# A change to a kernel

A Trainium2 kernel in raw Bass for eight cores. Each change is traced through the code before it is run; then its result is given, and at the end why.

## The inputs

From the reference program:

~~~python
kernel_name = 'mk_seq_postln_d1_jaxref_1024_d87385'
def setup_inputs(seed: int = 0):
    np.random.seed(seed)
    _w = jnp.asarray
    def _L0_attn_setup():
        import jax, jax.numpy as jnp
        import numpy as np
        SEQ_LEN = 2048
        DIM_EMB = 1024
        DIM_K = 1024
        DIM_V = 1024
        BATCH = 4
        key = jax.random.key(seed)
        kx, kq, kk, kv, ko = jax.random.split(key, 5)
        s = DIM_EMB ** (-0.5)
        return {'x': jax.random.normal(kx, (BATCH, SEQ_LEN, DIM_EMB), dtype=jnp.float32), 'Wq': jax.random.normal(kq, (DIM_EMB, DIM_K), dtype=jnp.float32) * s, 'Wk': jax.random.normal(kk, (DIM_EMB, DIM_K), dtype=jnp.float32) * s, 'Wv': jax.random.normal(kv, (DIM_EMB, DIM_V), dtype=jnp.float32) * s, 'Wo': jax.random.normal(ko, (DIM_V, DIM_V), dtype=jnp.float32) * DIM_V ** (-0.5)}
    _L0_attn_in = _L0_attn_setup()
    def _L0_ffn_setup():
        import jax, jax.numpy as jnp
        import numpy as np
        DIM = 1024
        HIDDEN = 3072
        SCALE = 1.0 / 127.0
        def _dequant(w_int, dtype):
            return w_int.astype(dtype) * jnp.asarray(SCALE, dtype)
        key = jax.random.key(seed)
        k_x, k_g, k_u, k_d = jax.random.split(key, 4)
        x = jax.random.normal(k_x, (4, 2048, DIM), dtype=jnp.float32)
        w_gate = jax.random.randint(k_g, (HIDDEN, DIM), -127, 128, dtype=jnp.int32)
        w_up = jax.random.randint(k_u, (HIDDEN, DIM), -127, 128, dtype=jnp.int32)
        w_down = jax.random.randint(k_d, (DIM, HIDDEN), -127, 128, dtype=jnp.int32)
        return {'x': x, 'w_gate': w_gate, 'w_up': w_up, 'w_down': w_down}
    _L0_ffn_in = _L0_ffn_setup()
    _d = {
        "L0_attn_x": _L0_attn_in["x"],
        "L0_attn_Wq": _L0_attn_in["Wq"],
        "L0_attn_Wk": _L0_attn_in["Wk"],
        "L0_attn_Wv": _L0_attn_in["Wv"],
        "L0_attn_Wo": _L0_attn_in["Wo"],
        "L0_ffn_w_gate": _L0_ffn_in["w_gate"],
        "L0_ffn_w_up": _L0_ffn_in["w_up"],
        "L0_ffn_w_down": _L0_ffn_in["w_down"],
    }
    _x0 = _d["L0_attn_x"]
    _d["L0_attn_x"] = jax.random.normal(jax.random.fold_in(jax.random.key(seed), 1), (16, 2048, 1024), dtype=_x0.dtype)
    del _x0
    return _d
~~~

## The kernel

This version passes the check below.

~~~python
import numpy as np
import concourse.bass as bass
import concourse.mybir as mybir
from concourse.bass_utils import run_bass_kernel_spmd
F32 = mybir.dt.float32
BF16 = mybir.dt.bfloat16
I32 = mybir.dt.int32
AF = mybir.ActivationFunctionType
ALU = mybir.AluOpType
AX = mybir.AxisListType
P = 128
S = 2048
D = 1024
H = 3072
NT = S // P
ND = D // P
NH = H // P
NG = NT // 4
SEQ_PER_CORE = 2
N_CORES = 8
NU = SEQ_PER_CORE * NT
NB = SEQ_PER_CORE * NG
INV_SQRT_DK = 1.0 / 32.0
DEQ = 1.0 / 127.0
EPS = 1e-5
KB = 1024
NXR = 3
NXT = 6
NV = 18
NE = 3
LAG = 2
NTP = 4
NHP = NH // 2
NBLK = NU // 2
ITS = ([(0, 0), (0, 1), (1, 0), (1, 1), (2, 0), (2, 1), (0, 2), (0, 3), (1, 2), (1, 3), (2, 2), (2, 3)]
       + [(hp, tp) for hp in range(3, NHP) for tp in range(NTP)])
NIT = len(ITS)
G_MM = 14
G_DVE = 12
G_ACT = 6
D_MM = 7
D_DVE = 8
LEAD = 10
def q_index(G, m):
    return m if G == 0 else step_index(4 * (G - 1) + m // 2) + m % 2
def step_index(u):
    return 8 + 4 * min(u, NU - 4) + 2 * max(u - (NU - 4), 0)
def v_index(u, h):
    return step_index(u) + (2 if u < NU - 4 else 0) + h
def build_program():
    nc = bass.Bass("TRN2", target_bir_lowering=False)
    x_d = nc.dram_tensor("x", [SEQ_PER_CORE, S, D], F32, kind="ExternalInput")
    xt_d = nc.dram_tensor("xt", [SEQ_PER_CORE, NG, P, ND, 512], F32, kind="ExternalInput")
    wqt_d = nc.dram_tensor("wqt", [2, 4, P, 2, 512], F32, kind="ExternalInput")
    wkt_d = nc.dram_tensor("wkt", [2, 4, P, 2, 512], F32, kind="ExternalInput")
    wvt_d = nc.dram_tensor("wvt", [2, 4, P, 2, 512], F32, kind="ExternalInput")
    wo_d = nc.dram_tensor("wo", [2, 4, P, 2, 512], F32, kind="ExternalInput")
    wgu_d = nc.dram_tensor("wgu", [NH, P, 2, ND, P], I32, kind="ExternalInput")
    wdt_d = nc.dram_tensor("wdt", [12, P, 4, 512], I32, kind="ExternalInput")
    out_d = nc.dram_tensor("out", [SEQ_PER_CORE, S, D], F32, kind="ExternalOutput")
    y_dram = nc.dram_tensor("ydram", [SEQ_PER_CORE * S, D], F32, kind="Internal")
    ybf_dram = nc.dram_tensor("ybf", [SEQ_PER_CORE * S, D], BF16, kind="Internal")
    wdx_dram = nc.dram_tensor("wdx", [12, P, 7, 512], BF16, kind="Internal")
    h_dram = nc.dram_tensor("hdram", [NBLK, P, NH, 256], BF16, kind="Internal")
    PS = nc.alloc_psum_tensor("PS", [P, 4096], F32)
    avail = nc.sbuf_bytes_remaining - 1024
    backing = nc.alloc_sbuf_tensor("backing", [P, avail], mybir.dt.uint8)
    base = nc.lookup_mloc(backing).addr
    def at(name, off, shape, dtype):
        return nc.alloc_sbuf_tensor_at(name, list(shape), dtype, offset=base + off)
    def bank(k, width=512):
        return PS[:, k * 512:k * 512 + width]
    maskb = at("maskb", 256, [P, P], BF16)
    nmax = at("nmax", 512, [P, 4], F32)
    rs = at("rs", 544, [P, 4], F32)
    ri = at("ri", 576, [P, 4], F32)
    mhalf = at("mhalf", 608, [P, 1], F32)
    stats = at("stats", 640, [P, 2, 2, 6], F32)
    mv = at("mv", 736, [P, 2, 2], F32)
    ve = at("ve", 768, [P, 2], F32)
    rstd = at("rstd", 800, [P, 2], F32)
    shift = at("shift", 832, [P, 2], F32)
    std = at("std", 864, [P, 2], F32)
    epsb = at("epsb", 896, [P, 1], F32)
    xr = [at(f"xr{i}", 2 * KB + 4 * KB * i, [P, D], F32) for i in range(NXR)]
    R = 14 * KB
    A = at("A", R, [P, ND, D], BF16)
    B = at("B", R + 16 * KB, [P, ND, D], BF16)
    wq = [at(f"wq{i}", R + 32 * KB + 8 * KB * i, [P, ND, 512], BF16) for i in range(2)]
    wk = [at(f"wk{i}", R + 130 * KB + 8 * KB * i, [P, ND, 512], BF16) for i in range(2)]
    wv = [at(f"wv{i}", R + 96 * KB + 8 * KB * i, [P, ND, 512], BF16) for i in range(2)]
    wo = [at(f"wo{i}", R + 112 * KB + 8 * KB * i, [P, ND, 512], BF16) for i in range(2)]
    xT = [at(f"xT{i}", R + 48 * KB + 8 * KB * i, [P, ND, 512], BF16) for i in range(NXT)]
    qT = [at(f"qT{i}", R + 32 * KB + 8 * KB * i, [P, ND, 512], BF16) for i in range(2)]
    V = [at(f"v{i}", R + (96 + 2 * i) * KB, [P, D], BF16) for i in range(NV)]
    E = [at(f"E{i}", o * KB, [P, S], BF16) for i, o in enumerate((146, 150, 154))]
    ET = [at(f"ET{i}", o * KB, [P, NT, P], BF16) for i, o in enumerate((158, 162, 166))]
    WA = [at(f"wa{i}", o * KB, [P, 2, ND, P], BF16) for i, o in enumerate((14, 28, 150))]
    WB = [at(f"wb{i}", o * KB, [P, 2, ND, P], BF16) for i, o in enumerate((18, 32, 162))]
    WS = [[at(f"ws{i}{j}", (o + 2 * j) * KB, [P, 2, 4, P], BF16) for j in range(3)]
          for i, o in enumerate((22, 36, 70))]
    ra = [at(f"ra{i}", o * KB, [P, ND, 512], BF16) for i, o in enumerate((170, 78, 198, 94))]
    rb = [at(f"rb{i}", o * KB, [P, ND, 512], BF16) for i, o in enumerate((178, 86, 102, 122))]
    ys = [[at(f"ys{i}{j}", o * KB, [P, 4, 512], BF16) for j, o in enumerate(of)]
          for i, of in enumerate(((186, 190, 194), (46, 50, 138), (110, 114, 118), (130, 134, 142)))]
    tmp = [at(f"tmp{i}", o * KB, [P, 512], F32) for i, o in enumerate([42, 44, 158, 160, *range(54, 70, 2)])]
    Tg, Cg, Tu, Cu, s12, s21 = [tmp[2 * i:2 * i + 2] for i in range(6)]
    wst = at("wst", 70 * KB, [P, 7, 512], BF16)
    hst = [at(f"hst{i}", o * KB, [P, 4, 2, 256], BF16) for i, o in enumerate((146, 154, 166))]
    def wd_comp(name, of):
        return [at(f"{name}{i}", o * KB, [P, 4, 512], BF16) for i, o in enumerate(of)]
    wd12 = wd_comp("wd12", (150, 162, 70))
    wd21 = wd_comp("wd21", (74, 28, 32))
    wds0 = wd_comp("wds0", (36, 182, 186))
    wd22 = wd_comp("wd22", (190, 194, 78))
    wd11 = wd_comp("wd11", (82, 86, 90))
    wds21 = wd_comp("wds21", (46, 50, 138))
    wds12 = wd_comp("wds12", (198, 202, 102))
    wd_all = (wd12, wd21, wds0, wd22, wd11, wds21, wds12)
    wd_place = (1, 2, 6, 3, 0, 5, 4)
    hb = [at(f"hb{i}", o * KB, [P, NH, 256], BF16) for i, o in enumerate((170, 110, 54))]
    hs = [[at(f"hs{i}{j}", o * KB, [P, 12, P], BF16) for j, o in enumerate(of)]
          for i, of in enumerate(((10, 106, 122), (134, 142, 146), (66, 125, 128)))]
    dT = [at(f"dT{i}", (42 + 2 * i) * KB, [P, 512], F32) for i in range(2)]
    xd = [at(f"xd{i}", o * KB, [P, D], F32) for i, o in enumerate((2, 6, 14, 18))]
    def sem(name):
        return nc.alloc_semaphore(name=name)
    wq_in = [[sem(f"wq_in{a}{i}") for i in range(4)] for a in range(2)]
    wk_in = [[sem(f"wk_in{a}{i}") for i in range(4)] for a in range(2)]
    wv_in = [[sem(f"wv_in{a}{i}") for i in range(4)] for a in range(2)]
    wo_in = [[sem(f"wo_in{a}{i}") for i in range(4)] for a in range(2)]
    xt_in = [sem(f"xt_in{i}") for i in range(NXT)]
    w_in = [sem(f"w_in{i}") for i in range(3)]
    wd_in = [[sem(f"wd_in{i}{n}") for n in range(3)] for i in range(7)]
    wst_in = sem("wst_in")
    wst_out = sem("wst_out")
    xr_in = [sem(f"xr_in{i}") for i in range(NXR)]
    yt_in = [sem(f"yt_in{i}") for i in range(NTP)]
    xd_in = [sem(f"xd_in{i}") for i in range(4)]
    hb_in = [sem(f"hb_in{i}") for i in range(3)]
    h_out = [sem(f"h_out{i}") for i in range(3)]
    et_in = [sem(f"et_in{i}") for i in range(NE)]
    y_out = [sem(f"y_out{i}") for i in range(NXR)]
    yb_out = [sem(f"yb_out{i}") for i in range(NXR)]
    o_out = [sem(f"o_out{i}") for i in range(4)]
    o_last = sem("o_last")
    pe_wp = sem("pe_wp")
    pe_proj = sem("pe_proj")
    pe_sc = sem("pe_sc")
    pe_att = sem("pe_att")
    pe_gu = sem("pe_gu")
    pe_dn = sem("pe_dn")
    act_wp = sem("act_wp")
    act_proj = sem("act_proj")
    act_exp = sem("act_exp")
    act_g = sem("act_g")
    act_d = sem("act_d")
    act_nrm = sem("act_nrm")
    act_std = sem("act_std")
    dve_wp = sem("dve_wp")
    dve_mask = sem("dve_mask")
    dve_nmax = sem("dve_nmax")
    dve_ri = sem("dve_ri")
    dve_res = sem("dve_res")
    dve_d = sem("dve_d")
    dve_st = sem("dve_st")
    dve_mv = sem("dve_mv")
    dve_nrm = sem("dve_nrm")
    dve_g = sem("dve_g")
    dve_w = sem("dve_w")
    dve_ws = sem("dve_ws")
    dve_yc = sem("dve_yc")
    dve_hs = sem("dve_hs")
    pool_const = sem("pool_const")
    pool_w = sem("pool_w")
    pool_yc = sem("pool_yc")
    dve_rstd = sem("dve_rstd")
    dve_shift = sem("dve_shift")
    dve_last = sem("dve_last")
    pool_ve = sem("pool_ve")
    pool_rstd = sem("pool_rstd")
    def w_buf(hp):
        return hp if hp < 3 else (hp + 1) % 2
    def w_loads(hp):
        return 32 * (1 if hp <= 2 else (hp + 1) // 2 if hp % 2 else hp // 2)
    def y_stores(u):
        return 16 * (u // NXR + 1)
    def h_stores(it, sl):
        return 16 * ((it - sl) // 3 + 1)
    def pe_program(e):
        for p in range(2):
            lw, rw = (wq, wk) if p == 0 else (wv, wo)
            l_in, r_in = (wq_in, wk_in) if p == 0 else (wv_in, wo_in)
            for quad in range(4):
                a, b = divmod(quad, 2)
                first = (4 * p + quad) % 2 * 4
                for kc in range(ND):
                    if quad < 3 and kc % 2 == 0:
                        e.wait_ge(l_in[a][kc // 2], 16)
                        e.wait_ge(r_in[b][kc // 2], 16)
                    for i in range(4):
                        if kc == 0 and 4 * p + quad >= 2:
                            done = 2 * (4 * p + quad - 2) + i // 2 + 1
                            e.wait_ge(dve_wp if i % 2 else act_wp, done)
                        mm = e.matmul(bank(first + i), lw[a][:, kc, i * P:(i + 1) * P], rw[b][:, kc, :],
                                      start=kc == 0, stop=kc == ND - 1)
                        if kc == ND - 1:
                            mm.then_inc(pe_wp, 1)
        def project_q(G, m):
            n = q_index(G, m)
            if m == 0:
                e.wait_ge(xt_in[G % NXT], 16 * (G // NXT + 1))
            if n == 0:
                e.wait_ge(act_wp, 16)
                e.wait_ge(dve_wp, 16)
            if n >= 2:
                e.wait_ge(act_proj, n - 1)
            for dc in range(ND):
                mm = e.matmul(bank(4 + (n + 1) % 2), A[:, dc, m * P:(m + 1) * P], xT[G % NXT][:, dc, :],
                              start=dc == 0, stop=dc == ND - 1)
            mm.then_inc(pe_proj, 1)
        def project_v(u):
            c = (u % 4) * P
            for h in range(2):
                n = v_index(u, h)
                e.wait_ge(act_proj, n - 1)
                for dc in range(ND):
                    mm = e.matmul(bank(4 + (n + 1) % 2), xT[(u // 4) % NXT][:, dc, c:c + P],
                                  B[:, dc, h * 512:(h + 1) * 512], start=dc == 0, stop=dc == ND - 1)
                mm.then_inc(pe_proj, 1)
        def scores(u):
            s, t = divmod(u, NT)
            g, j = divmod(t, 4)
            q = qT[(u // 4) % 2]
            e.wait_ge(act_proj, q_index(u // 4, ND - 1) + 1)
            if u > 0:
                e.wait_ge(act_exp, u)
            for c in range(g + 1):
                w = 512 if c < g else (j + 1) * P
                for dc in range(ND):
                    mm = e.matmul(bank(c, w), q[:, dc, j * P:(j + 1) * P], xT[(4 * s + c) % NXT][:, dc, 0:w],
                                  start=dc == 0, stop=dc == ND - 1)
            mm.then_inc(pe_sc, 1)
        def attend(u):
            s, t = divmod(u, NT)
            e.wait_ge(et_in[u % NE], 16 * (u // NE + 1))
            e.wait_ge(act_proj, v_index(u, 1) + 1)
            if u == NU - 2:
                e.wait_ge(act_proj, v_index(NU - 1, 1) + 1)
            elif u == NU - 1:
                e.wait_ge(dve_res, NU - 2)
            elif u > 0:
                e.wait_ge(dve_res, u)
            b0 = 4 if u == NU - 2 else 6
            for h in range(2):
                for k in range(t + 1):
                    mm = e.matmul(bank(b0 + h), ET[u % NE][:, k, :], V[(s * NT + k) % NV][:, h * 512:(h + 1) * 512],
                                  start=k == 0, stop=k == t)
            mm.then_inc(pe_att, 1)
        for m in range(ND):
            project_q(0, m)
        for u in range(NU):
            if u // 4 + 1 < NB:
                project_q(u // 4 + 1, 2 * (u % 4))
                project_q(u // 4 + 1, 2 * (u % 4) + 1)
            project_v(u)
            scores(u)
            if u >= LAG:
                attend(u - LAG)
        for u in range(NU - LAG, NU):
            attend(u)
        def gate_up(it):
            hp, tp = ITS[it]
            b = w_buf(hp)
            bk = [bank((6 * it + j) % 8) for j in range(6)]
            gp, gq, up, uq, gr, ur = bk
            M = it * G_DVE
            def product(out, w, y, start):
                for dc in range(4):
                    mm = e.matmul(out, w[:, dc, :], y[:, dc, :], start=start and dc == 0, stop=dc == 3,
                                  skip_group_check=not start)
                mm.then_inc(pe_gu, 1)
            def w_ready(n):
                if tp == 0 and hp < 3:
                    e.wait_ge(pool_w, 5 * hp + n)
                elif tp == 0:
                    e.wait_ge(dve_w, 5 * (hp - 3) + n)
            if tp == 0:
                e.wait_ge(w_in[b], w_loads(hp))
            if hp == 0:
                if tp < 2:
                    e.wait_ge(dve_yc, tp + 1)
                else:
                    e.wait_ge(pool_yc, tp - 1)
            if it == 0:
                e.wait_ge(act_exp, NU)
                e.wait_ge(act_proj, v_index(NU - 1, 1) + 1)
            if it == 1:
                e.wait_ge(dve_res, NU)
            if it >= 2:
                e.wait_ge(dve_g, M - 2 * G_DVE + 10)
            product(gp, WA[b][:, 0, 0:4], rb[tp][:, 0:4], True)
            if it >= 2:
                e.wait_ge(dve_g, M - 2 * G_DVE + 12)
            product(gq, WB[b][:, 0, 4:8], ra[tp][:, 4:8], True)
            if it >= 1:
                e.wait_ge(dve_g, M - G_DVE + 7)
            product(up, WA[b][:, 1, 0:4], rb[tp][:, 0:4], True)
            if it >= 1:
                e.wait_ge(dve_g, M - G_DVE + 8)
            product(uq, WB[b][:, 1, 4:8], ra[tp][:, 4:8], True)
            if it == 0:
                e.wait_ge(dve_res, NU - 1)
            if it >= 1:
                e.wait_ge(dve_g, M - G_DVE + 9)
            w_ready(1)
            product(gr, WS[b][0][:, 0], ys[tp][0], True)
            if it >= 1:
                e.wait_ge(dve_g, M - G_DVE + 11)
            product(ur, WS[b][0][:, 1], ys[tp][0], True)
            e.wait_ge(act_g, it * G_ACT + 1)
            w_ready(2)
            product(gp, WS[b][2][:, 0], rb[tp][:, 4:8], False)
            e.wait_ge(dve_g, M + 1)
            w_ready(3)
            product(gq, WS[b][1][:, 0], ra[tp][:, 0:4], False)
            e.wait_ge(act_g, it * G_ACT + 2)
            product(up, WS[b][2][:, 1], rb[tp][:, 4:8], False)
            e.wait_ge(dve_g, M + 2)
            product(uq, WS[b][1][:, 1], ra[tp][:, 0:4], False)
            e.wait_ge(act_g, it * G_ACT + 3)
            w_ready(4)
            product(gp, WA[b][:, 0, 4:8], ys[tp][2], False)
            e.wait_ge(act_g, it * G_ACT + 4)
            w_ready(5)
            product(gq, WB[b][:, 0, 0:4], ys[tp][1], False)
            e.wait_ge(dve_g, M + 5)
            product(up, WA[b][:, 1, 4:8], ys[tp][2], False)
            e.wait_ge(dve_g, M + 6)
            product(uq, WB[b][:, 1, 0:4], ys[tp][1], False)
        def down(blk):
            p, q, r = [bank(3 * (blk % 2) + j) for j in range(3)]
            h, (h0, h1, h2) = hb[blk % 3], hs[blk % 3]
            M = blk * D_DVE
            def product(out, a, w, start):
                for hc in range(12):
                    if blk == 0 and hc % 4 == 0:
                        e.wait_ge(wd_in[wd_all.index(w)][hc // 4], 16)
                    mm = e.matmul(out, a[:, hc, :], w[hc // 4][:, hc % 4, :],
                                  start=start and hc == 0, stop=hc == 11,
                                  skip_group_check=not start)
                mm.then_inc(pe_dn, 1)
            e.wait_ge(hb_in[blk % 3], 16 * (blk // 3 + 1))
            if blk == 0:
                e.wait_ge(dve_g, (NIT - 2) * G_DVE + 10)
            elif blk == 1:
                e.wait_ge(dve_g, (NIT - 1) * G_DVE + 11)
            else:
                e.wait_ge(dve_d, M - 2 * D_DVE + 7)
            product(p, h[:, 0:12, 0:P], wd12, True)
            if blk == 0:
                e.wait_ge(dve_g, (NIT - 2) * G_DVE + 12)
            elif blk >= 2:
                e.wait_ge(dve_d, M - 2 * D_DVE + 8)
            product(q, h[:, 12:24, P:256], wd21, True)
            if blk == 0:
                e.wait_ge(dve_g, (NIT - 1) * G_DVE + 7)
            e.wait_ge(dve_hs, 5 * blk + 1)
            product(r, h0, wds0, True)
            e.wait_ge(act_d, blk + 1)
            e.wait_ge(dve_hs, 5 * blk + 2)
            product(p, h1, wd22, False)
            e.wait_ge(dve_d, M + 1)
            e.wait_ge(dve_hs, 5 * blk + 3)
            product(q, h2, wd11, False)
            e.wait_ge(dve_d, M + 5)
            e.wait_ge(dve_hs, 5 * blk + 4)
            product(p, h[:, 12:24, 0:P], wds21, False)
            e.wait_ge(dve_d, M + 6)
            e.wait_ge(dve_hs, 5 * blk + 5)
            product(q, h[:, 0:12, P:256], wds12, False)
        for it in range(NIT):
            gate_up(it)
        for blk in range(NBLK):
            down(blk)
    def act_program(e):
        for p in range(2):
            dst = A if p == 0 else B
            for quad in range(4):
                a, b = divmod(quad, 2)
                for i in (0, 2):
                    k = 4 * (4 * p + quad) + i
                    e.wait_ge(pe_wp, k + 1)
                    e.activation(dst[:, a * 4 + i, b * 512:(b + 1) * 512], bank(k % 8), AF.Copy,
                                 scale=INV_SQRT_DK if p == 0 else 1.0).then_inc(act_wp, 1)
        def evict(n, dst):
            e.wait_ge(pe_proj, n + 1)
            e.copy(dst, bank(4 + (n + 1) % 2)).then_inc(act_proj, 1)
        for m in range(ND):
            evict(q_index(0, m), qT[0][:, m, :])
        for u in range(NU):
            G = u // 4 + 1
            if G < NB:
                for m in (2 * (u % 4), 2 * (u % 4) + 1):
                    evict(q_index(G, m), qT[G % 2][:, m, :])
            for h in range(2):
                evict(v_index(u, h), V[u % NV][:, h * 512:(h + 1) * 512])
            es = u % NE
            w = (u % NT + 1) * P
            e.wait_ge(dve_nmax, u + 1)
            if u >= NE:
                e.wait_ge(et_in[es], 16 * (u // NE))
            e.activation(E[es][:, 0:w], PS[:, 0:w], AF.Exp, bias=nmax[:, u % 4:u % 4 + 1], scale=1.0,
                         accum_out=rs[:, u % 4:u % 4 + 1]).then_inc(act_exp, 1)
        for it in range(NIT):
            k = it % 2
            gp, gq, up, uq, gr, ur = [bank((6 * it + j) % 8) for j in range(6)]
            M = it * G_MM
            e.wait_ge(pe_gu, M + 1)
            e.copy(Tg[k][:], gp).then_inc(act_g, 1)
            e.wait_ge(pe_gu, M + 3)
            if it >= 2:
                e.wait_ge(dve_g, (it - 1) * G_DVE)
            e.copy(Tu[k][:], up).then_inc(act_g, 1)
            e.wait_ge(pe_gu, M + 7)
            e.activation(s12[k][:], gp, AF.Silu, scale=DEQ).then_inc(act_g, 1)
            e.wait_ge(pe_gu, M + 8)
            e.activation(s21[k][:], gq, AF.Silu, scale=DEQ).then_inc(act_g, 1)
            e.wait_ge(dve_g, it * G_DVE + 7)
            e.activation(gr, Cg[k][:], AF.Silu, scale=DEQ).then_inc(act_g, 1)
            e.wait_ge(dve_g, it * G_DVE + 8)
            e.activation(ur, Tg[k][:], AF.Silu, scale=DEQ).then_inc(act_g, 1)
        for blk in range(NBLK):
            e.wait_ge(pe_dn, blk * D_MM + 1)
            if blk >= 2:
                e.wait_ge(dve_d, (blk - 2) * D_DVE + 4)
            e.copy(dT[blk % 2][:], bank(3 * (blk % 2))).then_inc(act_d, 1)
            for v in (2 * blk, 2 * blk + 1):
                r = xd[v % 4]
                e.wait_ge(dve_mv, NU + v + 1)
                e.activation(std[:, v % 2:v % 2 + 1], mv[:, v % 2, 1:2], AF.Sqrt, bias=epsb[:],
                             scale=1.0).then_inc(act_std, 1)
                e.wait_ge(dve_shift, v + 1)
                w = 512 if v == NU - 1 else D
                e.activation(r[:, 0:w], r[:, 0:w], AF.Identity, bias=shift[:, v % 2:v % 2 + 1],
                             scale=rstd[:, v % 2:v % 2 + 1]).then_inc(act_nrm, 1)
    def dve_program(e):
        for p in range(2):
            dst = A if p == 0 else B
            for quad in range(4):
                a, b = divmod(quad, 2)
                for i in (1, 3):
                    k = 4 * (4 * p + quad) + i
                    e.wait_ge(pe_wp, k + 1)
                    e.tensor_scalar_mul(dst[:, a * 4 + i, b * 512:(b + 1) * 512], bank(k % 8),
                                        INV_SQRT_DK if p == 0 else 1.0).then_inc(dve_wp, 1)
        def row_stats(r, sl, h):
            return e.bn_stats(stats[:, sl, h, :], r[:, h * 512:(h + 1) * 512])
        def normalise(r, L):
            sl = L % 2
            e.wait_ge(dve_st, L + 1)
            if L >= 2:
                e.wait_ge(pool_ve, L - 1)
            e.bn_aggr(mv[:, sl, :], stats[:, sl, :, :].rearrange("p a c -> p (a c)")).then_inc(dve_mv, 1)
            e.wait_ge(pool_rstd, L + 1)
            e.tensor_scalar(r[:], r[:], mv[:, sl, 0:1], rstd[:, sl:sl + 1],
                            ALU.subtract, ALU.mult).then_inc(dve_nrm, 1)
        def attended(u):
            r = xr[u % NXR]
            q4 = u % 4
            e.wait_ge(act_exp, u + 1)
            e.reciprocal(ri[:, q4:q4 + 1], rs[:, q4:q4 + 1]).then_inc(dve_ri, 1)
            e.wait_ge(pe_att, u + 1)
            e.wait_ge(dve_ri, u + 1)
            e.wait_ge(xr_in[u % NXR], 16 * (u // NXR + 1))
            pv = PS[:, 2048:3072] if u == NU - 2 else PS[:, 3072:4096]
            e.scalar_tensor_tensor(r[:], pv, ri[:, q4:q4 + 1], r[:],
                                   ALU.mult, ALU.add).then_inc(dve_res, 1)
            e.wait_ge(dve_res, u + 1)
            row_stats(r, u % 2, 0)
            row_stats(r, u % 2, 1).then_inc(dve_st, 1)
            normalise(r, u)
        def y_sum(tp, op):
            a, b, (t0, t1, t2) = ra[tp], rb[tp], ys[tp]
            if op == 0:
                e.wait_ge(yt_in[tp], 128)
                e.tensor_tensor(t2[:], a[:, 4:8, :], b[:, 4:8, :], ALU.add)
            elif op == 1:
                e.tensor_tensor(t0[:], a[:, 0:4, :], b[:, 4:8, :], ALU.add)
            elif op == 2:
                e.tensor_tensor(t1[:], a[:, 0:4, :], b[:, 0:4, :], ALU.add)
            elif op == 3:
                e.tensor_tensor(a[:, 4:8, :], a[:, 4:8, :], a[:, 0:4, :], ALU.subtract)
            else:
                e.tensor_tensor(b[:, 0:4, :], b[:, 0:4, :], b[:, 4:8, :], ALU.subtract).then_inc(dve_yc, 1)
        for u in range(NU):
            e.wait_ge(pe_sc, u + 1)
            if u >= 4:
                e.wait_ge(act_exp, u - 3)
            if u == 0:
                e.wait_ge(pool_const, 2)
            diag = PS[:, (u % NT) * P:(u % NT + 1) * P]
            e.tensor_tensor(diag, diag, maskb[:], ALU.add).then_inc(dve_mask, 1)
            e.wait_ge(dve_mask, u + 1)
            e.reduce_max(nmax[:, u % 4:u % 4 + 1], PS[:, 0:(u % NT + 1) * P], axis=AX.X,
                         negate=True).then_inc(dve_nmax, 1)
            if u >= LAG:
                attended(u - LAG)
            if 20 <= u < 25:
                y_sum(0, u - 20)
            if u >= NU - 5:
                y_sum(1, u - (NU - 5))
        for u in range(NU - LAG, NU):
            attended(u)
        def gate_up(it):
            k = it % 2
            gp, gq, up, uq, gr, ur = [bank((6 * it + j) % 8) for j in range(6)]
            M = it * G_MM
            A0 = it * G_ACT
            M0 = it * G_DVE
            h = hst[it % 3]
            def two(ap):
                return ap.rearrange("p (a b) -> p a b", a=2)
            e.wait_ge(pe_gu, M + 2)
            e.wait_ge(act_g, A0 + 1)
            e.tensor_tensor(Tg[k][:], gq, Tg[k][:], ALU.add).then_inc(dve_g, 1)
            e.wait_ge(pe_gu, M + 4)
            e.wait_ge(act_g, A0 + 2)
            e.tensor_tensor(Tu[k][:], uq, Tu[k][:], ALU.add).then_inc(dve_g, 1)
            e.wait_ge(pe_gu, M + 5)
            e.wait_ge(dve_g, M0 + 1)
            e.tensor_tensor(Tg[k][:], gr, Tg[k][:], ALU.add).then_inc(dve_g, 1)
            e.wait_ge(pe_gu, M + 6)
            e.wait_ge(dve_g, M0 + 2)
            e.tensor_tensor(Tu[k][:], ur, Tu[k][:], ALU.add).then_inc(dve_g, 1)
            e.wait_ge(pe_gu, M + 9)
            e.wait_ge(act_g, A0 + 3)
            if it >= 3:
                e.wait_ge(h_out[it % 3], h_stores(it - 3, it % 3))
            e.tensor_tensor(h[:, 2:4, 0, :], two(up), two(s12[k][:]), ALU.mult).then_inc(dve_g, 1)
            e.wait_ge(pe_gu, M + 10)
            e.wait_ge(act_g, A0 + 4)
            e.tensor_tensor(h[:, 0:2, 1, :], two(uq), two(s21[k][:]), ALU.mult).then_inc(dve_g, 1)
            e.wait_ge(pe_gu, M + 11)
            e.wait_ge(dve_g, M0 + 3)
            e.tensor_tensor(Cg[k][:], Tg[k][:], gp, ALU.subtract).then_inc(dve_g, 1)
            e.wait_ge(pe_gu, M + 12)
            e.tensor_tensor(Tg[k][:], Tg[k][:], gq, ALU.subtract).then_inc(dve_g, 1)
            e.wait_ge(pe_gu, M + 13)
            e.wait_ge(dve_g, M0 + 4)
            e.tensor_tensor(Cu[k][:], Tu[k][:], up, ALU.subtract).then_inc(dve_g, 1)
            e.wait_ge(dve_g, M0 + 9)
            e.wait_ge(act_g, A0 + 5)
            e.tensor_tensor(h[:, 0:2, 0, :], two(Cu[k][:]), two(gr), ALU.mult).then_inc(dve_g, 1)
            e.wait_ge(pe_gu, M + 14)
            e.tensor_tensor(Tu[k][:], Tu[k][:], uq, ALU.subtract).then_inc(dve_g, 1)
            e.wait_ge(dve_g, M0 + 11)
            e.wait_ge(act_g, A0 + 6)
            e.tensor_tensor(h[:, 2:4, 1, :], two(Tu[k][:]), two(ur), ALU.mult).then_inc(dve_g, 1)
        def w_sum(hp, op):
            b = w_buf(hp)
            a11, a12 = WA[b][:, :, 0:4, :], WA[b][:, :, 4:8, :]
            a21, a22 = WB[b][:, :, 0:4, :], WB[b][:, :, 4:8, :]
            if op == 0:
                e.wait_ge(w_in[b], w_loads(hp))
                e.tensor_tensor(WS[b][0][:], a11, a22, ALU.add).then_inc(dve_w, 1)
            elif op == 1:
                e.tensor_tensor(WS[b][2][:], a11, a12, ALU.add).then_inc(dve_w, 1)
            elif op == 2:
                e.tensor_tensor(WS[b][1][:], a21, a22, ALU.add).then_inc(dve_w, 1)
            elif op == 3:
                e.tensor_tensor(a12, a22, a12, ALU.subtract).then_inc(dve_w, 1)
            else:
                e.tensor_tensor(a21, a11, a21, ALU.subtract).then_inc(dve_w, 1)
        def wd_sums(n):
            e.wait_ge(wst_in, 16 * (n + 1))
            e.tensor_tensor(wst[:, 4, :], wst[:, 0, :], wst[:, 1, :], ALU.add)
            e.tensor_tensor(wst[:, 5, :], wst[:, 2, :], wst[:, 3, :], ALU.add)
            e.tensor_tensor(wst[:, 6, :], wst[:, 0, :], wst[:, 3, :], ALU.add)
            e.tensor_tensor(wst[:, 1, :], wst[:, 1, :], wst[:, 3, :], ALU.subtract)
            e.tensor_tensor(wst[:, 2, :], wst[:, 2, :], wst[:, 0, :], ALU.subtract).then_inc(dve_ws, 1)
        for it in range(NIT):
            gate_up(it)
            hp, tp = divmod(it, NTP)
            if 2 <= hp <= NHP - 2 and tp >= 1:
                for op in ((0, 1), (2, 3), (4,))[tp - 1]:
                    w_sum(hp + 1, op)
            if 3 <= hp <= 8 and tp in (1, 3):
                wd_sums(2 * hp - 6 + tp // 2)
        def h_sums(blk, ops):
            h, (h0, h1, h2) = hb[blk % 3], hs[blk % 3]
            a11, a21, a12, a22 = h[:, 0:12, 0:P], h[:, 0:12, P:256], h[:, 12:24, 0:P], h[:, 12:24, P:256]
            for op in ops:
                if op == 0:
                    e.wait_ge(hb_in[blk % 3], 16 * (blk // 3 + 1))
                    if blk >= 3:
                        e.wait_ge(pe_dn, (blk - 3) * D_MM + 5)
                    e.tensor_tensor(h0[:], a11, a22, ALU.add).then_inc(dve_hs, 1)
                elif op == 1:
                    e.tensor_tensor(h1[:], a11, a12, ALU.add).then_inc(dve_hs, 1)
                elif op == 2:
                    e.tensor_tensor(h2[:], a21, a22, ALU.add).then_inc(dve_hs, 1)
                elif op == 3:
                    e.tensor_tensor(a12, a22, a12, ALU.subtract).then_inc(dve_hs, 1)
                else:
                    e.tensor_tensor(a21, a11, a21, ALU.subtract).then_inc(dve_hs, 1)
        def down(blk):
            p, q, r = [bank(3 * (blk % 2) + j) for j in range(3)]
            T = dT[blk % 2]
            K = DEQ * DEQ
            va, vb = 2 * blk, 2 * blk + 1
            xa, xb = xd[va % 4], xd[vb % 4]
            lo, hi = slice(0, 512), slice(512, 1024)
            M = blk * D_MM
            M0 = blk * D_DVE
            e.wait_ge(pe_dn, M + 2)
            e.wait_ge(act_d, blk + 1)
            e.tensor_tensor(T[:], q, T[:], ALU.add).then_inc(dve_d, 1)
            if 1 <= blk < NBLK - 1:
                h_sums(blk + 1, (0, 1))
            e.wait_ge(pe_dn, M + 3)
            e.wait_ge(dve_d, M0 + 1)
            e.tensor_tensor(T[:], r, T[:], ALU.add).then_inc(dve_d, 1)
            e.wait_ge(dve_d, M0 + 2)
            e.wait_ge(xd_in[va % 4], 16 * (va // 4 + 1))
            e.scalar_tensor_tensor(xa[:, lo], T[:], K, xa[:, lo], ALU.mult, ALU.add).then_inc(dve_d, 1)
            e.wait_ge(xd_in[vb % 4], 16 * (vb // 4 + 1))
            e.scalar_tensor_tensor(xb[:, hi], T[:], K, xb[:, hi], ALU.mult, ALU.add).then_inc(dve_d, 1)
            e.wait_ge(pe_dn, M + 4)
            e.scalar_tensor_tensor(xa[:, hi], p, K, xa[:, hi], ALU.mult, ALU.add).then_inc(dve_d, 1)
            e.wait_ge(pe_dn, M + 5)
            e.scalar_tensor_tensor(xb[:, lo], q, K, xb[:, lo], ALU.mult, ALU.add).then_inc(dve_d, 1)
            e.wait_ge(dve_d, M0 + 6)
            row_stats(xa, va % 2, 1)
            row_stats(xb, vb % 2, 0)
            e.wait_ge(pe_dn, M + 6)
            e.scalar_tensor_tensor(xa[:, lo], p, -K, xa[:, lo], ALU.mult, ALU.add).then_inc(dve_d, 1)
            e.wait_ge(dve_d, M0 + 7)
            row_stats(xa, va % 2, 0).then_inc(dve_st, 1)
            aggregate(va)
            e.wait_ge(pe_dn, M + 7)
            e.scalar_tensor_tensor(xb[:, hi], q, -K, xb[:, hi], ALU.mult, ALU.add).then_inc(dve_d, 1)
            e.wait_ge(dve_d, M0 + 8)
            row_stats(xb, vb % 2, 1).then_inc(dve_st, 1)
            aggregate(vb)
            if blk + 1 < NBLK:
                h_sums(blk + 1, (2, 3, 4) if blk else range(5))
        def aggregate(v):
            sl = v % 2
            e.wait_ge(dve_st, NU + v + 1)
            if v >= 2:
                e.wait_ge(act_nrm, v - 1)
            e.bn_aggr(mv[:, sl, :], stats[:, sl, :, :].rearrange("p a c -> p (a c)")).then_inc(dve_mv, 1)
            e.wait_ge(act_std, v + 1)
            e.reciprocal(rstd[:, sl:sl + 1], std[:, sl:sl + 1]).then_inc(dve_rstd, 1)
            e.wait_ge(dve_rstd, v + 1)
            e.tensor_scalar(shift[:, sl:sl + 1], mv[:, sl, 0:1], rstd[:, sl:sl + 1], -1.0,
                            ALU.mult, ALU.mult).then_inc(dve_shift, 1)
            if v == NU - 1:
                r = xd[v % 4]
                e.wait_ge(dve_shift, v + 1)
                e.tensor_scalar(r[:, 512:D], r[:, 512:D], rstd[:, sl:sl + 1], shift[:, sl:sl + 1],
                                ALU.mult, ALU.add).then_inc(dve_last, 1)
        h_sums(0, range(5))
        for blk in range(NBLK):
            down(blk)
    def pool_program(e):
        def load_half(w, src, done, a):
            for i in range(4):
                e.dma_start(out=w[a][:, 2 * i:2 * i + 2, :], in_=src.ap()[a, i]).then_inc(done[a][i], 16)
        for i in range(4):
            e.dma_start(out=wq[0][:, 2 * i:2 * i + 2, :], in_=wqt_d.ap()[0, i]).then_inc(wq_in[0][i], 16)
            e.dma_start(out=wk[0][:, 2 * i:2 * i + 2, :], in_=wkt_d.ap()[0, i]).then_inc(wk_in[0][i], 16)
        load_half(wk, wkt_d, wk_in, 1)
        load_half(wq, wqt_d, wq_in, 1)
        load_half(wv, wvt_d, wv_in, 0)
        load_half(wo, wo_d, wo_in, 0)
        load_half(wo, wo_d, wo_in, 1)
        load_half(wv, wvt_d, wv_in, 1)
        def load_xt(G):
            e.dma_start(out=xT[G % NXT][:], in_=xt_d.ap()[G // NG, G % NG]).then_inc(xt_in[G % NXT], 16)
        def load_w(hp):
            b = w_buf(hp)
            e.dma_start(out=WA[b][:], in_=wgu_d.ap()[2 * hp]).then_inc(w_in[b], 16)
            e.dma_start(out=WB[b][:], in_=wgu_d.ap()[2 * hp + 1]).then_inc(w_in[b], 16)
        def w_sum(hp, op):
            b = w_buf(hp)
            a11, a12 = WA[b][:, :, 0:4, :], WA[b][:, :, 4:8, :]
            a21, a22 = WB[b][:, :, 0:4, :], WB[b][:, :, 4:8, :]
            if op == 0:
                e.wait_ge(w_in[b], w_loads(hp))
                e.tensor_tensor(WS[b][0][:], a11, a22, ALU.add).then_inc(pool_w, 1)
            elif op == 1:
                e.tensor_tensor(WS[b][2][:], a11, a12, ALU.add).then_inc(pool_w, 1)
            elif op == 2:
                e.tensor_tensor(WS[b][1][:], a21, a22, ALU.add).then_inc(pool_w, 1)
            elif op == 3:
                e.tensor_tensor(a12, a22, a12, ALU.subtract).then_inc(pool_w, 1)
            else:
                e.tensor_tensor(a21, a11, a21, ALU.subtract).then_inc(pool_w, 1)
        def y_sums(tp):
            a, b, (t0, t1, t2) = ra[tp], rb[tp], ys[tp]
            e.wait_ge(yt_in[tp], 128)
            e.tensor_tensor(t2[:], a[:, 4:8, :], b[:, 4:8, :], ALU.add)
            e.tensor_tensor(t0[:], a[:, 0:4, :], b[:, 4:8, :], ALU.add)
            e.tensor_tensor(t1[:], a[:, 0:4, :], b[:, 0:4, :], ALU.add)
            e.tensor_tensor(a[:, 4:8, :], a[:, 4:8, :], a[:, 0:4, :], ALU.subtract)
            e.tensor_tensor(b[:, 0:4, :], b[:, 0:4, :], b[:, 4:8, :], ALU.subtract).then_inc(pool_yc, 1)
        def load_wst(n):
            if n >= 1:
                e.wait_ge(wst_out, 16 * n)
            e.dma_start(out=wst[:, 0:4, :], in_=wdt_d.ap()[n]).then_inc(wst_in, 16)
            e.wait_ge(dve_ws, n + 1)
            e.dma_start(out=wdx_dram.ap()[n], in_=wst[:]).then_inc(wst_out, 16)
        for G in range(NG):
            load_xt(G)
        e.memset(mhalf[:], -0.5)
        e.memset(epsb[:], EPS)
        e.memset(maskb[:], 0.0).then_inc(pool_const, 1)
        e.wait_ge(pool_const, 1)
        e.affine_select(out=maskb[:], in_=maskb[:], compare_op=ALU.is_ge, fill=-1e30, base=0,
                        pattern=[[-1, P]], channel_multiplier=1).then_inc(pool_const, 1)
        def norm_scale(L):
            sl = L % 2
            e.wait_ge(dve_mv, L + 1)
            if L >= 2:
                e.wait_ge(dve_nrm, L - 1)
            e.tensor_scalar_add(ve[:, sl:sl + 1], mv[:, sl, 1:2], EPS).then_inc(pool_ve, 1)
            e.wait_ge(pool_ve, L + 1)
            e.tensor_tensor(rstd[:, sl:sl + 1], ve[:, sl:sl + 1], mhalf[:], ALU.pow).then_inc(pool_rstd, 1)
        def attended(u):
            norm_scale(u)
            e.wait_ge(dve_nrm, u + 1)
            e.dma_start(out=ybf_dram.ap()[u * P:(u + 1) * P, :], in_=xr[u % NXR][:]).then_inc(yb_out[u % NXR], 16)
        for u in range(NU):
            if u in (4, 6):
                load_xt(u // 2 + 2)
            if u in (NT, NT + 2):
                e.wait_ge(pe_sc, NT)
                load_xt(6 + (u - NT) // 2)
            if u == NU - 4:
                e.wait_ge(pe_proj, q_index(NB - 1, ND - 1) + 1)
                load_w(0)
            if u >= LAG:
                attended(u - LAG)
            if u >= NU - 3:
                for op in ((0, 1), (2, 3), (4,))[u - (NU - 3)]:
                    w_sum(0, op)
        e.wait_ge(pe_proj, v_index(NU - 1, 1) + 1)
        load_w(1)
        for u in range(NU - LAG, NU):
            attended(u)
        e.wait_ge(pe_att, NU)
        load_w(2)
        for op in range(5):
            w_sum(1, op)
        for op in range(5):
            w_sum(2, op)
        y_sums(2)
        y_sums(3)
        for hp in range(3, NHP):
            prev = hp - 3 if hp < 5 else hp - 2
            last = max(it for it in range(NIT) if ITS[it][0] == prev)
            e.wait_ge(pe_gu, (last + 1) * G_MM)
            load_w(hp)
            if hp == 4:
                e.wait_ge(pe_gu, 12 * G_MM)
            if 4 <= hp < 10:
                load_wst(2 * hp - 8)
                load_wst(2 * hp - 7)
    def sp_program(e):
        def load_x(u):
            if u >= NXR:
                e.wait_ge(y_out[u % NXR], y_stores(u - NXR))
                e.wait_ge(yb_out[u % NXR], y_stores(u - NXR))
            e.dma_start(out=xr[u % NXR][:], in_=x_d.ap()[u // NT, (u % NT) * P:(u % NT + 1) * P, :]
                        ).then_inc(xr_in[u % NXR], 16)
        def y_piece(r):
            tp, i = divmod(r, 8)
            dst = (rb if i >= 4 else ra)[tp]
            e.wait_ge(yb_out[r % NXR], y_stores(r))
            e.dma_start_transpose(dst[:, :, (i % 4) * P:(i % 4 + 1) * P],
                                  ybf_dram.ap()[r * P:(r + 1) * P, :]).then_inc(yt_in[tp], 16)
        def transpose(u):
            es = u % NE
            e.wait_ge(act_exp, u + 1)
            if u >= NE:
                e.wait_ge(pe_att, u - NE + 1)
            t = u % NT
            e.dma_start_transpose(ET[es][:, 0:t + 1, :], E[es][:, 0:(t + 1) * P]).then_inc(et_in[es], 16)
        def store_y(u):
            e.wait_ge(dve_nrm, u + 1)
            e.dma_start(out=y_dram.ap()[u * P:(u + 1) * P, :], in_=xr[u % NXR][:]).then_inc(y_out[u % NXR], 16)
        e.wait_ge(xt_in[0], 16)
        for u in range(NU):
            load_x(u)
            transpose(u)
            if u >= LAG:
                store_y(u - LAG)
            if LEAD <= u < LEAD + 20:
                y_piece(u - LEAD)
        e.wait_ge(pe_sc, NU)
        for r in range(20, 28):
            y_piece(r)
        store_y(NU - 2)
        e.wait_ge(pe_att, NU)
        for r in range(28, NU - 1):
            y_piece(r)
        store_y(NU - 1)
        y_piece(NU - 1)
        def store_h(it):
            hp, tp = ITS[it]
            e.wait_ge(dve_g, (it + 1) * G_DVE)
            e.dma_start(out=h_dram.ap()[4 * tp:4 * tp + 4, :, 2 * hp:2 * hp + 2, :]
                        .rearrange("b p c t -> p b (c t)"),
                        in_=hst[it % 3][:].rearrange("p b c t -> p b (c t)")).then_inc(h_out[it % 3], 16)
        def load_h(blk):
            for sl in range(3):
                e.wait_ge(h_out[sl], h_stores(NIT - NTP + blk // 4, sl))
            if blk >= 3:
                e.wait_ge(pe_dn, (blk - 2) * D_MM)
            e.dma_start(out=hb[blk % 3][:], in_=h_dram.ap()[blk]).then_inc(hb_in[blk % 3], 16)
        def load_wd(k):
            c, n = divmod(k, 3)
            e.wait_ge(wst_out, 16 * 12)
            e.dma_start(out=wd_all[c][n][:], in_=wdx_dram.ap()[4 * n:4 * n + 4, :, wd_place[c], :]
                        .rearrange("h p d -> p h d")).then_inc(wd_in[c][n], 16)
        def load_y(v):
            if v < 4:
                for sl in range(NXR):
                    e.wait_ge(y_out[sl], y_stores(max(u for u in range(NU) if u % NXR == sl)))
                    e.wait_ge(yb_out[sl], y_stores(max(u for u in range(NU) if u % NXR == sl)))
            else:
                e.wait_ge(o_out[v % 4], 16 * (v // 4))
            e.dma_start(out=xd[v % 4][:], in_=y_dram.ap()[v * P:(v + 1) * P, :]).then_inc(xd_in[v % 4], 16)
        def store_out(v):
            w = D
            if v == NU - 1:
                w = 512
                e.wait_ge(dve_last, 1)
                e.dma_start(out=out_d.ap()[v // NT, (v % NT) * P:(v % NT + 1) * P, w:D],
                            in_=xd[v % 4][:, w:D]).then_inc(o_last, 16)
            e.wait_ge(act_nrm, v + 1)
            e.dma_start(out=out_d.ap()[v // NT, (v % NT) * P:(v % NT + 1) * P, 0:w],
                        in_=xd[v % 4][:, 0:w]).then_inc(o_out[v % 4], 16)
        for it in range(NIT):
            store_h(it)
            if it == NIT - 8:
                load_y(0)
                load_y(1)
                for k in range(4):
                    load_wd(k)
            if it == NIT - 5:
                e.wait_ge(pe_gu, (NIT - 4) * G_MM)
                for k in range(4, 7):
                    load_wd(k)
            if it == NIT - 4:
                e.wait_ge(pe_gu, (NIT - 3) * G_MM)
                for k in range(7, 11):
                    load_wd(k)
                load_h(0)
            if it == NIT - 3:
                e.wait_ge(pe_gu, (NIT - 2) * G_MM)
                for k in range(11, 18):
                    load_wd(k)
            if it == NIT - 2:
                e.wait_ge(pe_gu, (NIT - 1) * G_MM)
                for k in range(18, 21):
                    load_wd(k)
                load_h(1)
        load_h(2)
        load_y(2)
        load_y(3)
        for blk in range(NBLK):
            store_out(2 * blk)
            store_out(2 * blk + 1)
            if blk + 3 < NBLK:
                load_h(blk + 3)
            if blk + 2 < NBLK:
                load_y(2 * blk + 4)
                load_y(2 * blk + 5)
        for sl in range(4):
            e.wait_ge(o_out[sl], 16 * (NU // 4))
        e.wait_ge(o_last, 16)
    with nc.Block() as block:
        block.tensor(pe_program)
        block.scalar(act_program)
        block.vector(dve_program)
        block.gpsimd(pool_program)
        block.sync(sp_program)
    return nc
def halves(w):
    return np.ascontiguousarray(w.reshape(4, 2, P, 2, 512).transpose(3, 0, 2, 1, 4))
def kernel(L0_attn_x, L0_attn_Wq, L0_attn_Wk, L0_attn_Wv, L0_attn_Wo,
           L0_ffn_w_gate, L0_ffn_w_up, L0_ffn_w_down):
    x = np.ascontiguousarray(np.asarray(L0_attn_x, dtype=np.float32))
    nb = x.shape[0]
    xt = np.ascontiguousarray(x.reshape(nb, NG, 512, ND, P).transpose(0, 1, 4, 3, 2))
    wqt = halves(np.asarray(L0_attn_Wq, dtype=np.float32).T)
    wkt = halves(np.asarray(L0_attn_Wk, dtype=np.float32).T)
    wvt = halves(np.asarray(L0_attn_Wv, dtype=np.float32).T)
    wo = halves(np.asarray(L0_attn_Wo, dtype=np.float32))
    wg = np.asarray(L0_ffn_w_gate, dtype=np.int32).reshape(NH, P, ND, P).transpose(0, 3, 2, 1)
    wu = np.asarray(L0_ffn_w_up, dtype=np.int32).reshape(NH, P, ND, P).transpose(0, 3, 2, 1)
    wgu = np.ascontiguousarray(np.stack([wg, wu], axis=2))
    wdt = np.ascontiguousarray(np.asarray(L0_ffn_w_down, dtype=np.int32).T.reshape(2, 12, P, 2, 512)
                               .transpose(1, 2, 0, 3, 4)).reshape(12, P, 4, 512)
    nc = build_program()
    in_maps = []
    for c in range(N_CORES):
        q = slice(c * SEQ_PER_CORE, (c + 1) * SEQ_PER_CORE)
        in_maps.append({"x": x[q], "xt": xt[q], "wqt": wqt, "wkt": wkt, "wvt": wvt, "wo": wo,
                        "wgu": wgu, "wdt": wdt})
    res = run_bass_kernel_spmd(nc, in_maps, core_ids=list(range(N_CORES)))
    out = np.concatenate([r["out"] for r in res.results], axis=0)
    return out.astype(np.float32)
~~~

## The check

Each version is built for the chip and then run in the instruction-level simulator with its race detector on. The run must end, and the outputs must be finite and agree with the reference within bounds. A version can fail by a data race, a semaphore race, a deadlock, NaN or inf, wrong values, a read of memory that it has not written, or a refusal by the build. The simulator fills memory that was never written with NaN and refuses most reads of bytes that still belong to an earlier tile.

## Change 1, to the kernel above

~~~diff
--- before.py
+++ after.py
@@ -396,6 +396,12 @@
         def evict(n, dst):
             e.wait_ge(pe_proj, n + 1)
             e.copy(dst, bank(4 + (n + 1) % 2)).then_inc(act_proj, 1)
+        def y_piece(r):
+            tp, i = divmod(r, 8)
+            dst = (rb if i >= 4 else ra)[tp]
+            e.wait_ge(yb_out[r % NXR], y_stores(r))
+            e.dma_start_transpose(dst[:, :, (i % 4) * P:(i % 4 + 1) * P],
+                                  ybf_dram.ap()[r * P:(r + 1) * P, :]).then_inc(yt_in[tp], 16)
         for m in range(ND):
             evict(q_index(0, m), qT[0][:, m, :])
         for u in range(NU):
@@ -412,6 +418,8 @@
                 e.wait_ge(et_in[es], 16 * (u // NE))
             e.activation(E[es][:, 0:w], PS[:, 0:w], AF.Exp, bias=nmax[:, u % 4:u % 4 + 1], scale=1.0,
                          accum_out=rs[:, u % 4:u % 4 + 1]).then_inc(act_exp, 1)
+            if LEAD <= u < LEAD + 20:
+                y_piece(u - LEAD)
         for it in range(NIT):
             k = it % 2
             gp, gq, up, uq, gr, ur = [bank((6 * it + j) % 8) for j in range(6)]
@@ -797,8 +805,6 @@
             transpose(u)
             if u >= LAG:
                 store_y(u - LAG)
-            if LEAD <= u < LEAD + 20:
-                y_piece(u - LEAD)
         e.wait_ge(pe_sc, NU)
         for r in range(20, 28):
             y_piece(r)
~~~

### Trace

1. Hunks.
 - Hunk 1 defines `y_piece(r)` inside `act_program`. It waits on `yb_out[r % 3]`, reads `ybf_dram`, writes `ra`/`rb[tp]` and increments `yt_in[tp]` by 16.
 - Hunk 2 calls `y_piece(u - LEAD)` on the Activation queue after the exp of u, for u = 10..29 (r = 0..19).
 - Hunk 3 removes the same 20 calls from SP. SP keeps r = 20..31 and every `transpose(u)`.

2. Names and operand legality. `P`, `NXR`, `y_stores`, `ra`, `rb`, `ybf_dram` and `yt_in` are all in the enclosing scope. The source is bf16 and the destination is SBUF. The Trainium skill's DMA page permits the plain transpose from SP or ACT, so the engine is legal. Closed.

3. Source bytes. Could ACT read `ybf_dram` before Pool has stored it? r = 0 (u = 10) waits `yb_out[0]` >= 16, r = 10 (u = 20) waits `yb_out[1]` >= 64, and r = 19 (u = 29) waits `yb_out[1]` >= 112. Could store r+3 help fill the count for r? That store needs `dve_nrm` r+4, hence `load_x(r+3)`, which itself waits `yb_out` for r in full. The counts are unambiguous, and the wait inside `y_piece` closes this.

4. Destination bytes.
 - r = 0..7 go to ra0/rb0 at 170..186 KB, above ET2's end at 170, so nothing live is there.
 - r = 8..11 go to ra1 at 78..86 KB, which is xT[2]. It holds only G = 2, and its last reader is scores(15). At u = 18 ACT has passed `e.wait_ge(dve_nmax, u + 1)`, and DVE had waited `pe_sc` 19. Matmuls complete in program order, so scores(15) is done.
 - r = 12..15 go to rb1 at 86..94 KB, xT[3]. Its last reader is also scores(15), and u = 22 is later still.
 - r = 16..19 go to ra2 at 198..206 KB, which is unused during attention.
 The lost `act_exp` wait of SP is therefore not needed for these bytes.

5. Consumers and counts. `y_sum(0)` at DVE u = 20 waits `yt_in[0]` 128, from ACT u = 10..17. `y_sum(1)` at u = 27 needs r = 8..15, from ACT u = 18..25. For tp = 2, r = 16..19 come from ACT and r = 20..23 from SP. Can 128 be met by a mixture that omits a piece? Eight increments of 16 make exactly 128, so all must land. No semaphore race.

6. Deadlock. ACT at u = 10 waits for Pool's store of 0, made in Pool's u = 2. At u = 29 it waits for store 19, in Pool's u = 21. By then Pool has passed only `pe_sc` 16; its `pe_proj` wait at u = 28 comes after store 19. Store 19 needs DVE's `attended(19)` in DVE's u = 21, which needs exps far behind ACT. No cycle.

7. Neighbours on the crossbar. What other transposes are in flight? SP runs `e.dma_start_transpose(ET[es][:, 0:t + 1, :], E[es][:, 0:(t + 1) * P])` after `act_exp` u+1. ACT issues its own transpose directly after that same exp of u. At u = 10, exp 10 releases `transpose(10)` on SP, while ACT's `y_piece(0)` needs only `yb_out[0]` >= 16, long since met. SP never waits `yt_in`. ACT waits `et_in[es]` only three steps late, before its next exp into that slot; at u = 13 it waits for transpose 10. So `transpose(10)` and `y_piece(0)` have no order, nor do most pairs up to u = 29.

8. Does that matter when the bytes are disjoint? The Trainium skill's DMA page on silent corruption says the transposes from SP and those from ACT are two streams. In flight together, rows land in wrong columns of both destinations, and the later stream must wait for the earlier one's full count. Before the change all transposes came from SP, a single stream. Now ET and ra/rb can both be corrupted, and no line supplies the wait. Raw Bass adds none by itself.

9. Tail. SP's r = 20 waits `pe_sc` 32, which does not cover completion of ACT's r = 19, so the hand-over between streams is unordered too.

10. Forecast. Addresses, counts and progress all close; the two unordered transpose streams do not, on nearly every step from u = 10. The likeliest first report is a race between an SP transpose and an ACT transpose. The doubt is whether the simulator's detector covers this shared-crossbar hazard; if it tracks byte overlap only, the version passes.

Verdict before the run: it fails with a data race (chance of passing: 36 in 100).

### Result

The version failed with a data race.

~~~text
RaceCondition: Serialization hazard (transpose DMA then transpose DMA): the earlier instruction completes at semaphore $183 >= 48 and engine Activation has only waited for $183 >= 32 when the current instruction issues; two descriptor streams (different issuing engines or SWDGE queues) may have crossbar transposes in flight at the same time. On trn2 both complete with status ok while whole source rows can land in the wrong columns of both destinations. Make that engine wait for the value the earlier instruction completes at, its full completion count: a smaller count, or waiting only until the earlier instruction has issued, is not enough.
Earlier instruction:
I-12878 :  SP DmaTransposeAnt out=[dt.bfloat16@ET2_99_set:[[2048, 128], [128, 9], [1, 128]]] in=[dt.bfloat16@E2_96_set:[[2048, 128], [1, 1152]]] tile_src_rows=16 tile_src_cols=128  update:S[et_in2]+=16
Current instruction:
I-8181 : ACT DmaTransposeAnt out=[dt.bfloat16@ra0_115_set:[[4096, 128], [512, 8], [1, 128]]] in=[dt.bfloat16@ybf_set:[[1024, 128], [1, 1024]]] tile_src_rows=16 tile_src_cols=128  update:S[yt_in0]+=16
~~~

## Trying a fix

Step 7 found this fault. The nine-block SP instruction on `et_in2` is `transpose(8)`; ACT's waited 32 covers only `transpose(5)` when `y_piece(0)` issues. A repair must order both directions, drain transposes 8 and 9 too, and close step 9's tail.

~~~diff
--- before.py
+++ after.py
@@ -420,4 +420,6 @@
                          accum_out=rs[:, u % 4:u % 4 + 1]).then_inc(act_exp, 1)
             if LEAD <= u < LEAD + 20:
+                for v in range(u - NE + 1, u + 1):
+                    e.wait_ge(et_in[v % NE], 16 * (v // NE + 1))
                 y_piece(u - LEAD)
         for it in range(NIT):
@@ -796,4 +798,7 @@
                 e.wait_ge(pe_att, u - NE + 1)
             t = u % NT
+            if LEAD < u <= LEAD + 20:
+                r = u - 1 - LEAD
+                e.wait_ge(yt_in[r // 8], 16 * (r % 8 + 1))
             e.dma_start_transpose(ET[es][:, 0:t + 1, :], E[es][:, 0:(t + 1) * P]).then_inc(et_in[es], 16)
         def store_y(u):
~~~

ACT now drains transposes through u before `y_piece(u - LEAD)`, and SP drains that piece before `transpose(u + 1)`; u = 30 covers r = 19 before SP's r = 20. The alternation keeps every partial count unambiguous. `transpose(u)` needs `attend(u - 3)` and the store of u - 3, both reachable before exp u + 1, so no cycle appears. The remaining risk is an unseen ordering lost by moving the pieces. Chance of passing: 92 in 100.

The patched version passed the check.

The run confirms that the patched version passes the check; it was not run on a chip. The two waits cure the fault: each of Activation's 20 pieces follows transpose u in full, and `transpose(u + 1)` follows that piece. At u = 30 the same wait closes the hand-over of step 9. What goes is the overlap of the two streams, and exp u + 1 now queues behind `transpose(u)`. Neither hunk was tested alone.

## Why change 1 failed

The rule, stated by the message and by the Trainium skill's DMA page, is that transposes issued from SP and from Activation are two streams. The later stream must wait for the earlier one's full completion count, even where the bytes are disjoint.

In the original kernel both kinds were issued from SP, one stream, so no such wait was needed.

A run on trn2 could give wrong values without an error: by the message, both transposes complete with status ok while whole source rows can land in the wrong columns of both destinations.

The trace in hindsight. Steps 7 and 8 decided it: two issuing engines, and an `et_in` wait three steps late.

Step 7 worked with `transpose(10)`, while the report names an earlier transpose. Both lack the wait at u = 10, so the cause is the same.

The doubt in step 10, whether the detector sees a crossbar hazard without byte overlap, is settled: it does. That doubt kept the chance of passing as high as 36 in 100, although step 8 already had the rule.

The unordered hand-over in step 9, from Activation's r = 19 to SP's r = 20, follows from the code but was not run to a report. The patched version orders it by SP's wait for `yt_in[2]` >= 64 before `transpose(30)`.

To carry over. When a change moves a DMA transpose to another issuing engine, check that each transpose on either engine waits for the full completion count of every transpose the other engine may still have in flight, even where the bytes are disjoint. Where the two streams alternate, as here, a wait before the first transpose alone is not enough.
